# A change to a kernel

A Trainium2 kernel in raw Bass. Each change is traced through the code before it is run; then its result is given, and at the end why.

## The inputs

From the reference program:

~~~python
kernel_name = 'mk_decoder_preln_d1_seqx_r2_f2cef7'
~~~

The reference program's inputs, by name, type and shape:

~~~text
x: float32 [8, 224, 512]
ctx_1024: float32 [8, 750, 512]
mask_1x1xSxS2_fk0: float32 [1, 1, 224, 750]
L0_attn_qkv_w: float32 [1536, 512]
L0_attn_proj_w: float32 [512, 512]
L0_attn_proj_b: float32 [512]
L0_attn_curvature: float32 [1, 4, 1, 1]
L0_xattn_Wq: float32 [512, 512]
L0_xattn_bq: float32 [512]
L0_xattn_Wk: float32 [512, 512]
L0_xattn_bk: float32 [512]
L0_xattn_Wv: float32 [512, 512]
L0_xattn_bv: float32 [512]
L0_xattn_Wo: float32 [512, 512]
L0_xattn_bo: float32 [512]
L0_ffn_w_q: float32 [512, 2048]
L0_ffn_bn_gamma: float32 [2048]
L0_ffn_bn_beta: float32 [2048]
L0_ffn_keys: float32 [8, 128, 2, 128]
L0_ffn_down_embed: float32 [16384, 512]
L0_ffn_up_embed: float32 [16384, 512]
~~~

## The kernel

This version passes the check below. Parts that the changes do not touch are left out, as marked.

~~~python
from contextlib import ExitStack
import concourse.bass as bass
from concourse import mybir
F32 = mybir.dt.float32
U32 = mybir.dt.uint32
ALU = mybir.AluOpType
ACT = mybir.ActivationFunctionType
AX_X = mybir.AxisListType.X
B, S, D = 8, 224, 512
SC = 750
H, HD = 16, 32
N_SDPA, N_HYP, N_COS = 6, 4, 6
N_DOT = N_SDPA + N_COS
HEADS = (*range(N_SDPA), *range(N_SDPA + N_HYP, H), *range(N_SDPA, N_SDPA + N_HYP))
P = 128
KC = D // P
TT = 112
NT = S // TT
CT, NC = 125, SC // 125
HC = SC // 2
HB = 3 * TT
NU = NT * H
HYW = TT + S
LN_EPS = 1e-5
NEG = -3.0e38
SQRT_HD = float(HD) ** 0.5
# ... lines 27 to 33 left out
        self.sem, self.per = sem, per
    def at(self, b, n):
        return b * self.per + n
def self_units():
    return ([(t, h) for t in range(NT) for h in range(N_DOT)]
            + [(t, h) for t in range(NT) for h in range(N_DOT, H)])
UNITS = self_units()
N_SDOT = NT * N_DOT
def build_attention(nc, a, x2_dram):
    with ExitStack() as ctx:
        def sb(name, shape, dt=F32):
            return ctx.enter_context(nc.sbuf_tensor(name, shape, dt))
        def psum(name, shape):
            return ctx.enter_context(nc.psum_tensor(name, shape, F32))
        def sem(name):
            return ctx.enter_context(nc.semaphore(name))
        def steps(name, per):
            return Steps(sem(name), per)
# ... lines 52 to 60 left out
        bq = sb("bq", [P, KC])
        bk = sb("bk", [P, KC])
        rot_cos = sb("rot_cos", [TT, NT, HD])
        rot_sin = sb("rot_sin", [TT, NT, HD])
        curv = sb("curv", [P, N_HYP])
# ... lines 66 to 68 left out
        causal = sb("causal", [TT, HYW])
        half = sb("half", [TT, 40])
        minus_half = sb("minus_half", [TT, NT])
        neg_curv = sb("neg_curv", [P, N_HYP])
        inv_curv = sb("inv_curv", [P, N_HYP])
        root_inv_curv = sb("root_inv_curv", [P, N_HYP])
        norm_add = sb("norm_add", [TT, N_COS + N_HYP])
        factor = sb("factor", [TT, 2 * NT, H])
        x_in = sb("x_in", [TT, NT, D])
        ctx_t = sb("ctx_t", [P, KC, SC])
        k_t = sb("k_t", [P, KC, SC])
        v_c = sb("v_c", [CT, NC, D])
        x_b = sb("x_b", [TT, NT, D])
        x_n = sb("x_n", [TT, NT, D])
        act_t = sb("act_t", [P, KC, S])
        stats = sb("stats", [TT, NT, 6])
        mean_var = sb("mean_var", [TT, NT, 2])
        var_eps = sb("var_eps", [TT, NT])
        rstd = sb("rstd", [TT, NT])
        qk = sb("qk", [TT, 2 * NT, D + P])
# ... lines 89 to 97 stand in the diff
        room = prob[:].rearrange("p i n -> p (i n)")
        rot_a = room[:, 0:2 * D].rearrange("p (i n) -> p i n", i=2)
        rot_b = room[:, 2 * D:4 * D].rearrange("p (i n) -> p i n", i=2)
        squares = neg_s[:, 0:2, 0:(N_COS + N_HYP) * HD]
        prob_t = sb("prob_t", [P, 2, 2 * HB])
        row_sum = sb("row_sum", [TT, NU])
        inv_sum = sb("inv_sum", [NU, TT])
# ... lines 105 to 112 stand in the diff
        ps_o = [psum(f"ps_o{i}", [P, 512]) for i in range(2)]
        passed_dve = sem("passed_dve")
        passed_pool = sem("passed_pool")
        weights_in = sem("weights_in")
        tables_in = sem("tables_in")
        x_loaded = steps("x_loaded", 16)
        ctx_loaded = steps("ctx_loaded", 16)
        consts = sem("consts")
        pool_consts = sem("pool_consts")
# ... lines 122 to 127 left out
        k_done = steps("k_done", 2 * KC)
        k_ready = steps("k_ready", 2 * KC)
        qkv_done = steps("qkv_done", 3 * NT)
        rot_parts = steps("rot_parts", 2 * NT)
        rot_ready = steps("rot_ready", 2 * NT)
        vs_ready = steps("vs_ready", NT)
        sq_ready = steps("sq_ready", 2 * NT)
        sq_used = steps("sq_used", 2 * NT)
        sums_ready = steps("sums_ready", 1)
# ... lines 137 to 143 stand in the diff
        hyp_sq_ready = steps("hyp_sq_ready", 1)
        hyp_root_ready = steps("hyp_root_ready", 1)
        hyp_sum_ready = steps("hyp_sum_ready", 1)
        hyp_ln_ready = steps("hyp_ln_ready", 1)
        s_done = steps("s_done", N_SDOT)
        s_shifted = steps("s_shifted", NU)
        p_ready = steps("p_ready", NU)
        p_tr = steps("p_tr", NU)
        pt_ready = steps("pt_ready", NU)
        pv_done = steps("pv_done", NU)
        sum_tr = steps("sum_tr", 2)
        inv_ready = steps("inv_ready", 2)
        inv_spread_done = steps("inv_spread_done", 2 * NT)
        proj_done = steps("proj_done", 2 * NT)
        x1_ready = steps("x1_ready", NT)
        x1b_ready = steps("x1b_ready", 1)
# ... lines 160 to 166 stand in the diff
        cp_ready = steps("cp_ready", NU)
        cp_tr = steps("cp_tr", 2 * NU)
        cpt_ready = steps("cpt_ready", 2 * NU)
        cpv_done = steps("cpv_done", NU)
        x2_ready = steps("x2_ready", NT)
        x2_stored = steps("x2_stored", 16)
        def out_t(t, h):
            return ps_o[t][HD * (h % 4):HD * (h % 4 + 1), (h // 4) * TT:(h // 4 + 1) * TT]
# ... lines 175 to 181 left out
        def _(sp):
            def weight(dst, src):
                sp.dma_start(dst[:], src.rearrange("(c p) n -> p c n", p=P)).then_inc(weights_in, 16)
            sp.dma_start(x_in[:], batch_of(x_v, 0)).then_inc(x_loaded.sem, 16)
            sp.dma_start(ctx_t[:], batch_of(ctx_v, 0)).then_inc(ctx_loaded.sem, 16)
            for dst, src in ((w_k, "wk"), (w_qkv, "w_qkv_t"), (w_v, "wv"), (w_proj, "w_proj_t"), (w_q, "wq"),
                             (w_o, "wo")):
                weight(dst, a[src])
# ... lines 190 to 196 left out
        def _(pe):
            def k_group(b, g, n):
                c, part = g // 2, g % 2
                for kc in range(KC):
                    mm = nc.tensor.matmul(bank[n % 4][:, 0:HC], w_k[:, kc, c * P:(c + 1) * P],
                                          ctx_t[:, kc, part * HC:(part + 1) * HC],
                                          start=(kc == 0), stop=(kc == KC - 1))
                mm.then_inc(k_done.sem, 1)
            def act_transpose(b, t):
                for c in range(KC):
                    mm = nc.tensor.transpose(ps_t[t][:, c * TT:(c + 1) * TT], x_n[:, t, c * P:(c + 1) * P],
                                             ident[0:TT, 0:TT])
                mm.then_inc(act_tr.sem, 1)
            def spread_sums(b, k):
                pe.wait_ge(inv_ready.sem, inv_ready.at(b, k + 1))
                for t in range(NT):
                    for c in range(KC):
                        mm = nc.tensor.matmul(ps_t[t][:, c * TT:(c + 1) * TT], head_rows[:, t * KC + c, :], inv_sum[:],
                                              start=True, stop=True)
                    mm.then_inc(inv_spread_done.sem, 1)
            def project(out, w, t, done):
                for kc in range(KC):
                    mm = nc.tensor.matmul(out[0:TT, :], act_t[:, kc, t * TT:(t + 1) * TT], w[:, kc, :],
                                          start=(kc == 0), stop=(kc == KC - 1))
                mm.then_inc(done.sem, 1)
            def v_group(b, j):
                if j >= 4:
                    pe.wait_ge(v_ready.sem, v_ready.at(b, j - 3))
                for kc in range(KC):
                    mm = nc.tensor.matmul(bank[j % 4][0:CT, :], ctx_t[:, kc, j * CT:(j + 1) * CT], w_v[:, kc, :],
                                          start=(kc == 0), stop=(kc == KC - 1))
                mm.then_inc(v_done.sem, 1)
            pe.wait_ge(weights_in, 16 * 6)
            pe.wait_ge(pool_consts, 3)
            with pe.Fori(0, B) as b:
# ... lines 232 to 237 left out
                for j in range(3 * NT):
                    t, part = j // 3, j % 3
                    if part == 0:
# ... lines 241 to 245 left out
                    for kc in range(KC):
                        mm = nc.tensor.matmul(bank[j % 4][0:TT, :], act_t[:, kc, t * TT:(t + 1) * TT],
                                              w_qkv[:, kc, part * D:(part + 1) * D],
                                              start=(kc == 0), stop=(kc == KC - 1))
                    mm.then_inc(qkv_done.sem, 1)
                for g, last in zip(range(4, 8), ((vs_ready, 1), (rot_parts, 3), (rot_parts, 4), (vs_ready, 2))):
                    pe.wait_ge(last[0].sem, last[0].at(b, last[1]))
                    k_group(b, g, g + 2)
                for g in range(3 * NT):
# ... lines 255 to 285 stand in the diff
                    if u >= 2:
                        pe.wait_ge(pt_ready.sem, pt_ready.at(b, u - 1))
                    for j in range(t + 1):
                        mm = nc.tensor.transpose(ps_t[u % 2][0:TT, j * TT:(j + 1) * TT],
                                                 prob[:, u % 3, j * TT:(j + 1) * TT], ident[0:TT, 0:TT])
                    mm.then_inc(p_tr.sem, 1)
                def weigh(u):
                    t, h = UNITS[u]
                    pe.wait_ge(pt_ready.sem, pt_ready.at(b, u + 1))
                    for j in range(t + 1):
                        mm = nc.tensor.matmul(out_t(t, h), v_s[:, j, h * HD:(h + 1) * HD],
                                              prob_t[0:TT, u % 2, j * TT:(j + 1) * TT], start=(j == 0), stop=(j == t))
                    mm.then_inc(pv_done.sem, 1)
# ... lines 299 to 307 left out
                nc.tensor.transpose(ps_t[0][0:NU, 0:TT], row_sum[:], ident[0:TT, 0:TT]).then_inc(sum_tr.sem, 1)
# ... lines 309 to 317 left out
                    pe.wait_ge(xn_ready.sem, xn_ready.at(b, NT + t + 1))
                    act_transpose(b, t)
                pe.wait_ge(act_ready.sem, act_ready.at(b, 3 * NT))
                pe.wait_ge(v_ready.sem, v_ready.at(b, NC))
                for c in range(KC):
                    for kc in range(KC):
                        mm = nc.tensor.matmul(bank[c][:, 0:S], w_q[:, kc, c * P:(c + 1) * P], act_t[:, kc, :],
                                              start=(kc == 0), stop=(kc == KC - 1))
# ... lines 326 to 337 stand in the diff
                    for i in range(2):
                        if u >= 1:
                            pe.wait_ge(cpt_ready.sem, cpt_ready.at(b, 2 * u - 1 + i))
                        for j in range(3):
                            o = (3 * i + j) * CT
                            mm = nc.tensor.transpose(ps_t[i][0:CT, j * TT:(j + 1) * TT], prob[:, u % 3, o:o + CT],
                                                     ident[0:TT, 0:TT])
                        mm.then_inc(cp_tr.sem, 1)
                def cross_weigh(u):
                    t, h = u // H, u % H
                    for j in range(NC):
                        if j % 3 == 0:
                            pe.wait_ge(cpt_ready.sem, cpt_ready.at(b, 2 * u + j // 3 + 1))
                        mm = nc.tensor.matmul(out_t(t, h), v_c[:, j, h * HD:(h + 1) * HD],
# ... lines 352 to 358 stand in the diff
                    if 3 <= u < NU + 3:
                        cross_turn(u - 3)
                    if u >= 4:
                        cross_weigh(u - 4)
                nc.tensor.transpose(ps_t[0][0:NU, 0:TT], row_sum[:], ident[0:TT, 0:TT]).then_inc(sum_tr.sem, 1)
                spread_sums(b, 1)
                for t in range(NT):
                    pe.wait_ge(act_ready.sem, act_ready.at(b, 3 * NT + t + 1))
                    project(ps_o[t], w_o, t, proj_done)
        @block.vector
        def _(dve):
            dve.wait_ge(tables_in, 16 * 9)
            nc.vector.tensor_scalar(mask_bias[:], mask[:], -1.0, 1.0, ALU.mult, ALU.add)
# ... lines 372 to 376 left out
            nc.vector.tensor_scalar(neg_curv[:], curv[:], -1.0, None, ALU.mult)
            nc.vector.reciprocal(inv_curv[:], curv[:])
            nc.vector.drain()
            nc.vector.tensor_scalar(mask_bias[:], mask_bias[:], -1.0e10, None, ALU.mult)
# ... lines 381 to 383 left out
            def norm(b, src, k):
                for t in range(NT):
                    nc.vector.bn_stats(stats[:, t, :], src[:, t, :])
# ... lines 387 to 390 left out
                nc.vector.tensor_scalar(var_eps[:], mean_var[:, :, 1], LN_EPS, None, ALU.add)\
                    .then_inc(var_ready.sem, 1)
                dve.wait_ge(rstd_ready.sem, rstd_ready.at(b, k + 1))
                for t in range(NT):
                    nc.vector.tensor_scalar(x_n[:, t, :], src[:, t, :], mean_var[:, t, 0:1], rstd[:, t:t + 1],
                                            ALU.subtract, ALU.mult).then_inc(xn_ready.sem, 1)
            def act_out(b, k, t):
                dve.wait_ge(act_tr.sem, act_tr.at(b, NT * k + t + 1))
                nc.vector.tensor_copy(act_t[:, :, t * TT:(t + 1) * TT],
                                      ps_t[t][:, 0:KC * TT].rearrange("p (c n) -> p c n", c=KC))\
                    .then_inc(act_ready.sem, 1)
            def v_out(b, j):
                dve.wait_ge(v_done.sem, v_done.at(b, j + 1))
                nc.vector.tensor_tensor(v_c[:, j, :], bank[j % 4][0:CT, :], bv[0:CT, :], ALU.add)\
                    .then_inc(v_ready.sem, 1)
            def inverses(b, k):
                dve.wait_ge(sum_tr.sem, sum_tr.at(b, k + 1))
                nc.vector.reciprocal(inv_sum[:], ps_t[0][0:NU, 0:TT]).then_inc(inv_ready.sem, 1)
            def outputs(b, k):
                for t in range(NT):
                    dve.wait_ge(inv_spread_done.sem, inv_spread_done.at(b, NT * k + t + 1))
                    nc.vector.tensor_copy(inv_spread[:, t, :], ps_t[t][:, 0:KC * TT])
                nc.vector.drain()
                for t in range(NT):
                    nc.vector.tensor_tensor(act_t[:, :, t * TT:(t + 1) * TT],
                                            ps_o[t][:, 0:KC * TT].rearrange("p (c n) -> p c n", c=KC),
                                            inv_spread[:, t, :].rearrange("p (c n) -> p c n", c=KC), ALU.mult)\
                        .then_inc(act_ready.sem, 1)
            with dve.Fori(0, B) as b:
# ... lines 420 to 423 left out
                for r in range(2 * NT):
                    t, part = r // 2, r % 2
                    j = 3 * t + part
# ... lines 427 to 429 left out
                    src = bank[j % 4][0:TT, :].rearrange("p (h s d) -> p h s d", h=H, s=2)
                    parts = rot_b[:, part, :].rearrange("p (h s d) -> p h s d", h=H, s=2)
                    nc.vector.tensor_tensor(rot_a[:, part, :].rearrange("p (h d) -> p h d", h=H),
                                            bank[j % 4][0:TT, :].rearrange("p (h d) -> p h d", h=H),
                                            spread(rot_cos[:, t, :], 1, H), ALU.mult)
                    for s in range(2):
                        last = nc.vector.tensor_tensor(parts[:, :, s, :], src[:, :, 1 - s, :],
                                                       spread(rot_sin[:, t, s * HD // 2:(s + 1) * HD // 2], 1, H),
                                                       ALU.mult)
                    last.then_inc(rot_parts.sem, 1)
                for r in range(2 * NT):
                    dve.wait_ge(sq_ready.sem, sq_ready.at(b, r + 1))
                    nc.vector.tensor_reduce(sums[:, r, :], squares[:, r % 2, :].rearrange("p (h d) -> p h d", d=HD),
                                            AX_X, ALU.add).then_inc(sq_used.sem, 1)
                nc.vector.drain()
                nc.vector.tensor_tensor(sums[:], sums[:], spread(norm_add[:], 1, 2 * NT), ALU.add)\
# ... lines 446 to 448 left out
                times = qk[:, :, D:].rearrange("p r (h d) -> p r h d", d=HD)
                nc.vector.tensor_copy(times[:, 0:2 * NT:2, :, 0], norms[:, 0:2 * NT:2, N_COS:])
                nc.vector.tensor_scalar(times[:, 1:2 * NT:2, :, 0], norms[:, 1:2 * NT:2, N_COS:], -1.0, None, ALU.mult)
                nc.vector.drain()
                nc.vector.reciprocal(factor[:, :, N_SDPA:N_DOT], sums[:, :, 0:N_COS])
                nc.vector.drain()
                nc.vector.tensor_scalar(factor[:, 0:2 * NT:2, N_SDPA:N_DOT], factor[:, 0:2 * NT:2, N_SDPA:N_DOT],
                                        SQRT_HD, None, ALU.mult)
                nc.vector.drain()
                for r in range(2 * NT):
                    view = qk[:, r, 0:D].rearrange("p (h d) -> p h d", h=H)
                    nc.vector.tensor_tensor(view, view, spread(factor[:, r, :], 2, HD), ALU.mult)\
# ... lines 461 to 472 stand in the diff
                    dve.wait_ge(hyp_done.sem, hyp_done.at(b, g + 1))
                    nc.vector.tensor_scalar(arg[:, hh, t * TT:t * TT + nk], bank[hh][0:TT, 0:nk],
                                            neg_curv[0:TT, hh:hh + 1], 1.0 + 1e-7, ALU.mult, ALU.max)\
                        .then_inc(arg_ready.sem, 1)
                def shift(u):
                    t, h = UNITS[u]
                    nk, off = (t + 1) * TT, t * TT
                    if u < N_SDOT:
                        dve.wait_ge(s_done.sem, s_done.at(b, u + 1))
                        src = bank[u % 4][0:TT, 0:nk]
                    else:
                        src = hyp[:, h - N_DOT, off:off + nk]
# ... lines 485 to 487 left out
                    nc.vector.tensor_tensor_reduce(neg_s[:, u % 3, 0:nk], src, causal[:, off:off + nk], -1.0, 3.4e38,
                                                   ALU.add, ALU.min, neg_max[:, u:u + 1]).then_inc(s_shifted.sem, 1)
                def turned(u):
                    t, h = UNITS[u]
                    nk = (t + 1) * TT
                    dve.wait_ge(p_tr.sem, p_tr.at(b, u + 1))
                    if u >= 2:
                        dve.wait_ge(pv_done.sem, pv_done.at(b, u - 1))
                    nc.vector.tensor_copy(prob_t[0:TT, u % 2, 0:nk], ps_t[u % 2][0:TT, 0:nk])\
                        .then_inc(pt_ready.sem, 1)
# ... lines 498 to 515 stand in the diff
                    if u >= 3:
                        turned(u - 3)
                dve.wait_ge(pv_done.sem, pv_done.at(b, NU))
                inverses(b, 0)
                for j in range(NC // 2):
                    v_out(b, j)
                outputs(b, 0)
                dve.wait_ge(xb_ready.sem, xb_ready.at(b, 1))
                dve.wait_ge(x2_stored.sem, x2_stored.at(b, 16))
                for t in range(NT):
                    dve.wait_ge(proj_done.sem, proj_done.at(b, t + 1))
                    nc.vector.tensor_tensor(x1[:, t, :], ps_o[t][0:TT, :], x_b[:, t, :], ALU.add)\
                        .then_inc(x1_ready.sem, 1)
                nc.vector.drain()
                norm(b, x1, 1)
                for j in range(NC // 2, NC):
# ... lines 532 to 537 stand in the diff
                    if u >= 3:
                        dve.wait_ge(cp_ready.sem, cp_ready.at(b, u - 2))
                    nc.vector.scalar_tensor_tensor(neg_s[:, u % 3, :].rearrange("p (i n) -> p i n", i=2),
                                                   ps_s[u % 2][0:TT, :, 0:HC], 1.0 / SQRT_HD,
                                                   mask[:, t, :].rearrange("p (i n) -> p i n", i=2),
                                                   ALU.mult, ALU.mult).then_inc(cs_masked.sem, 1)
                def shifted(u):
                    t = u // H
                    dve.wait_ge(cs_masked.sem, cs_masked.at(b, u + 1))
                    dve.sem_inc(passed_dve, 1)
                    nc.vector.tensor_tensor_reduce(neg_s[:, u % 3, :], neg_s[:, u % 3, :], mask_bias[:, t, :], -1.0, 3.4e38,
                                                   ALU.add, ALU.min, neg_max[:, u:u + 1]).then_inc(cs_shifted.sem, 1)
# ... lines 550 to 557 left out
                for t in range(NT):
                    dve.wait_ge(proj_done.sem, proj_done.at(b, NT + t + 1))
                    nc.vector.tensor_tensor(x2[:, t, :], ps_o[t][0:TT, :], x_b[:, t, :], ALU.add)\
                        .then_inc(x2_ready.sem, 1)
        @block.scalar
        def _(act):
            for dst, src in ((mask, a["mask"].rearrange("(t p) s -> p t s", p=TT)),
                             (curv, a["curv"]), (rot_cos, a["rot_cos"].rearrange("(t p) d -> p t d", p=TT)),
                             (rot_sin, a["rot_sin"].rearrange("(t p) d -> p t d", p=TT)),
                             (bk, a["bk"]), (bq, a["bq"]),
                             (proj_b, a["proj_b"].partition_broadcast(P)), (bv, a["bv"].partition_broadcast(P)),
                             (bo, a["bo"].partition_broadcast(P))):
                act.dma_start(dst[:], src).then_inc(tables_in, 16)
            act.sem_inc(x2_stored.sem, 16)
            act.wait_ge(consts, 1)
            nc.scalar.activation(root_inv_curv[:], inv_curv[:], ACT.Sqrt)
            def k_out(b, g, n):
                act.wait_ge(k_done.sem, k_done.at(b, g + 1))
                c, part = g // 2, g % 2
                nc.scalar.activation(k_t[:, c, part * HC:(part + 1) * HC], bank[n % 4][:, 0:HC], ACT.Identity,
                                     bias=bk[:, c:c + 1]).then_inc(k_ready.sem, 1)
            nc.scalar.drain().then_inc(consts, 1)
            with act.Fori(0, B) as b:
                for g in range(4):
                    k_out(b, g, g)
                for t in range(NT):
                    j = 3 * t + 2
                    act.wait_ge(qkv_done.sem, qkv_done.at(b, j + 1))
# ... lines 586 to 610 stand in the diff
                        act.wait_ge(cp_tr.sem, cp_tr.at(b, 2 * u - 4))
                    nc.scalar.activation(prob[:, u % 3, :], neg_s[:, u % 3, :], ACT.Exp, bias=neg_max[:, u:u + 1],
                                         scale=-1.0, accum_out=row_sum[:, u:u + 1]).then_inc(cp_ready.sem, 1)
                def cross_turned(u):
                    for i in range(2):
                        act.wait_ge(cp_tr.sem, cp_tr.at(b, 2 * u + i + 1))
                        if u >= 2 and i == 0:
                            act.wait_ge(cpv_done.sem, cpv_done.at(b, u - 1))
                        nc.scalar.copy(prob_t[0:CT, u % 2, i * HB:(i + 1) * HB], ps_t[i][0:CT, 0:HB])\
                            .then_inc(cpt_ready.sem, 1)
                for u in range(NU + 3):
                    if u >= 3:
                        cross_turned(u - 3)
                    if u < NU:
                        cross_exp(u)
                act.wait_ge(x2_ready.sem, x2_ready.at(b, NT))
                act.dma_start(batch_of(x2_v, b), x2[:]).then_inc(x2_stored.sem, 16)
            act.wait_ge(x2_stored.sem, 16 * (B + 1))
        @block.gpsimd
# ... lines 630 to 635 stand in the diff
                                    pattern=[[-1, P]], channel_multiplier=1).then_inc(pool_consts, 1)
            nc.gpsimd.affine_select(out=head_rows[:].rearrange("r k (g d) -> r k g d", d=HD),
                                    in_=head_rows[:].rearrange("r k (g d) -> r k g d", d=HD),
                                    compare_op=ALU.not_equal, fill=1.0, base=0,
                                    pattern=[[-4, NT * KC], [-1, 4], [0, HD]], channel_multiplier=1)
            nc.gpsimd.affine_select(out=causal[:, 0:TT], in_=causal[:, 0:TT], compare_op=ALU.is_ge, fill=NEG, base=0,
                                    pattern=[[-1, TT]], channel_multiplier=1)
            nc.gpsimd.affine_select(out=causal[:, TT:], in_=causal[:, TT:], compare_op=ALU.is_ge, fill=NEG, base=TT,
                                    pattern=[[-1, S]], channel_multiplier=1).then_inc(pool_consts, 1)
            pool.wait_ge(consts, 2)
            with pool.Fori(0, B) as b:
# ... lines 647 to 650 left out
                nc.gpsimd.tensor_tensor(x_b[:], x_in[:], spread(proj_b[0:TT, :], 1, NT), ALU.add)\
                    .then_inc(xb_ready.sem, 1)
                for r in range(2 * NT):
                    pool.wait_ge(rot_parts.sem, rot_parts.at(b, r + 1))
                    nc.gpsimd.tensor_tensor(qk[:, r, 0:D], rot_a[:, r % 2, :], rot_b[:, r % 2, :], ALU.add)\
                        .then_inc(rot_ready.sem, 1)
                    pool.wait_ge(rot_ready.sem, rot_ready.at(b, r + 1))
                    if r >= 2:
                        pool.wait_ge(sq_used.sem, sq_used.at(b, r - 1))
                    heads = qk[:, r, N_SDPA * HD:D]
                    nc.gpsimd.tensor_tensor(squares[:, r % 2, :], heads, heads, ALU.mult).then_inc(sq_ready.sem, 1)
                pool.wait_ge(sums_ready.sem, sums_ready.at(b, 1))
                nc.gpsimd.tensor_tensor(norms[:].rearrange("p r h -> p (r h)"), sums[:].rearrange("p r h -> p (r h)"),
# ... lines 664 to 670 stand in the diff
HF = 8
KD = 128
NK = 128
TOP = 8
NF = 2 * HF
TOK = B * S
NTF = TOK // P
QC = 4
QN = TOK // QC
TPB = 4
# ... lines 681 to 693 left out
def build_queries(nc, a, x2_dram, xn_all, top_val, top_idx, ident):
    with ExitStack() as ctx:
        def sb(name, shape, dt=F32):
            return ctx.enter_context(nc.sbuf_tensor("q_" + name, shape, dt))
        def psum(name, shape):
            return ctx.enter_context(nc.psum_tensor("q_" + name, shape, F32))
        def sem(name):
            return ctx.enter_context(nc.semaphore("q_" + name))
# ... lines 702 to 747 left out
        def _(sp):
# ... lines 749 to 753 left out
            k_v = a["keys_t"].rearrange("p (f n) -> f p n", n=NK)
            def block_in(f, s):
                src = w_v[bass.ds(f, 1)].rearrange("o p c n -> (o p) c n")
                sp.dma_start(w_q[:, s], src).then_inc(w_loaded[s], 16)
                src = k_v[bass.ds(f, 1)].rearrange("o p n -> (o p) n")
                sp.dma_start(keys[:, s], src).then_inc(w_loaded[s], 16)
# ... lines 760 to 770 left out
        def _(pool):
# ... lines 772 to 787 left out
            def second(f, s):
                pool.wait_ge(best_done, f + 3)
                for dst, src in ((top_val, best), (top_idx, best_at)):
                    last = nc.gpsimd.tensor_copy(dst[:, bass.ds(f, 1), 0:NTF, :].rearrange("p o n k -> p (o n) k"),
                                                 src[:, s])
                last.then_inc(best_kept, 1)
            in_turn(pool, first, second)
        @block.tensor
        def _(pe):
            pe.sem_inc(turned, 2)
            pe.sem_inc(sims_done, 1)
            with pe.Fori(0, NTF // 2) as i:
                for s in range(2):
                    pe.wait_ge(normed, 2 * i + s + 1)
                    pe.wait_ge(turned_out, 2 * i + s + 1)
                    for c in range(KC):
                        mm = nc.tensor.transpose(ps_q[s][:, c * P:(c + 1) * P], xn[:, s, c * P:(c + 1) * P], ident[:])
                    mm.then_inc(turned, 1)
            def first(f, s):
                half = f // 2 if isinstance(f, int) else None
                pe.wait_ge(w_loaded[s], 32 * (half + 1) if half is not None else (f - s) * 16 + 32)
                for c in range(QC):
                    if not isinstance(f, int) or f > 0:
                        pe.wait_ge(q_ready, QC * f - QC + c + 1)
                    for kc in range(KC):
                        mm = nc.tensor.matmul(ps_q[c][:, 0:QN], w_q[:, s, kc, :], xn_t[:, kc, c * QN:(c + 1) * QN],
                                              start=(kc == 0), stop=(kc == KC - 1))
                    mm.then_inc(q_done, 1)
            def second(f, s):
                pe.wait_ge(q_ready, QC * f + QC)
                for i in range(NTF):
                    if i % TPB == 0:
                        pe.wait_ge(sims_ready, n_banks * f + i // TPB + 1)
                    mm = nc.tensor.matmul(ps_m[i // TPB][:, (i % TPB) * NK:(i % TPB + 1) * NK],
                                          q_t[:, s, i * P:(i + 1) * P], keys[:, s, :], start=True, stop=True)
                mm.then_inc(sims_done, 1)
# ... lines 824 to 826 left out
        def _(dve):
            with dve.Fori(0, NTF // 2) as i:
                for s in range(2):
# ... lines 830 to 834 left out
                    nc.vector.tensor_scalar(var_eps[:], mean_var[:, 1:2], LN_EPS, None, ALU.add).then_inc(var_ready, 1)
# ... lines 836 to 838 left out
                    nc.vector.tensor_scalar(xn[:, s, :], x_in[:, s, :], mean_var[:, 0:1], rstd[:], ALU.subtract,
                                            ALU.mult).then_inc(normed, 1)
            def first(f, s):
# ... lines 842 to 847 left out
                nc.vector.tensor_scalar(var_eps[:], mean_var[:, 1:2], BN_EPS, None, ALU.add).then_inc(bn_var, 1)
                dve.wait_ge(bn_rstd, f + 1)
                nc.vector.tensor_tensor(scale[:, s:s + 1], rstd[:], gamma[:, bass.ds(f, 1)], ALU.mult)
                nc.vector.drain()
                nc.vector.tensor_tensor(shift[:, s:s + 1], mean_var[:, 0:1], scale[:, s:s + 1], ALU.mult)
# ... lines 853 to 855 left out
            def second(f, s):
# ... lines 857 to 862 left out
                for i in range(NTF):
                    last = nc.vector.max_index(best_at[:, s, i, :], best[:, s, i, :], sims[:, s, i * P:(i + 1) * P])
                last.then_inc(best_done, 1)
# ... lines 866 to 869 left out
        def _(act):
            act.sem_inc(turned_out, 2)
            act.sem_inc(sims_ready, n_banks)
            with act.Fori(0, NTF // 2) as i:
                for s in range(2):
                    act.wait_ge(turned, 2 * i + s + 1 + 2)
                    nc.scalar.copy(xn_t[:, :, bass.ds((2 * i + s) * P, P)],
                                   ps_q[s][:].rearrange("p (c n) -> p c n", c=KC)).then_inc(turned_out, 1)
            def first(f, s):
# ... lines 879 to 881 left out
                for c in range(QC):
                    nc.scalar.activation(q_t[:, s, c * QN:(c + 1) * QN], ps_q[c][:, 0:QN], ACT.Identity,
                                         bias=shift[:, s:s + 1], scale=scale[:, s:s + 1]).then_inc(q_ready, 1)
            def second(f, s):
                act.wait_ge(sims_done, f + 2)
                act.wait_ge(best_done, f + 1)
                for k in range(n_banks):
                    n = min(TPB, NTF - k * TPB) * NK
                    nc.scalar.copy(sims[:, s, k * TPB * NK:k * TPB * NK + n], ps_m[k][:, 0:n])\
                        .then_inc(sims_ready, 1)
            in_turn(act, first, second)
def build_experts(nc, a, x2_dram, out, xn_all, top_val, top_idx, ident):
    with ExitStack() as ctx:
        def sb(name, shape, dt=F32):
            return ctx.enter_context(nc.sbuf_tensor("e_" + name, shape, dt))
        def psum(name, shape):
            return ctx.enter_context(nc.psum_tensor("e_" + name, shape, F32))
        def sem(name):
            return ctx.enter_context(nc.semaphore("e_" + name))
        HALF = HF // 2
        rows = sb("rows", [P, HALF, TOP, 2 * D])
# ... lines 903 to 915 left out
        at = sb("at", [P, HF, TOP], U32)
# ... lines 917 to 958 left out
        def _(pool):
            nc.gpsimd.iota(eight[:], [[1, TOP]], channel_multiplier=0, allow_small_or_imprecise_dtypes=True)\
                .then_inc(iota_ready, 1)
            with pool.Fori(0, NTF) as t:
                for half in range(2):
# ... lines 964 to 969 left out
                    for g in range(HALF):
                        pool.wait_ge(rows_used, HF * t + HALF * half + g + 1)
                        pool.sem_inc(passed, 1)
                        for k in range(TOP):
                            pool.indirect_dma_start(
                                rows[:, g, k, :], None, table[:, :],
# ... lines 976 to 978 left out
        def _(dve):
            def choose(t):
                def of(top, half):
                    return top[:, half * HF:(half + 1) * HF, bass.ds(t, 1), :].rearrange("p h o k -> p h (o k)")
                nc.vector.tensor_tensor(pair[:], spread(of(top_val, 0), 3, TOP), spread(of(top_val, 1), 2, TOP), ALU.add)
# ... lines 984 to 998 left out
                for half in range(2):
# ... lines 1000 to 1003 left out
                    nc.vector.tensor_tensor(match[:], match[:], spread(of(top_idx, half), 2, TOP), ALU.mult)
                    nc.vector.drain()
                    nc.vector.tensor_reduce(chosen[:, half, :], match[:].rearrange("p h k j -> p (h k) j"), AX_X,
                                            ALU.add)
                nc.vector.drain()
                here = idx_all[:, bass.ds(t, 1), :].rearrange("p o k -> p (o k)")
                nc.vector.scalar_tensor_tensor(here, chosen[:, 0, :], float(NK), chosen[:, 1, :], ALU.mult, ALU.add)\
                    .then_inc(idx_ready, 2)
                dve.wait_ge(soft_out, t + 1)
                nc.vector.tensor_reduce(soft_sum[:], soft[:], AX_X, ALU.add)
                nc.vector.drain()
                nc.vector.reciprocal(soft_sum[:], soft_sum[:])
                nc.vector.drain()
                nc.vector.tensor_tensor(gate_all[:, bass.ds(t, 1), :].rearrange("p o (h k) -> p (o h) k", k=TOP),
                                        soft[:], spread(soft_sum[:], 2, TOP), ALU.mult)
                nc.vector.drain()
            def weights(t, n):
                s = n % 2
                dve.wait_ge(tanh_ready, HF * t + n + 1)
                nc.vector.scalar_tensor_tensor(tanh[:, s, :], tanh[:, s, :], 1.0, hidden[:, s, :], ALU.add, ALU.mult)
                nc.vector.drain()
                nc.vector.scalar_tensor_tensor(weight[:, s, :], tanh[:, s, :], 0.5,
                                               gate_all[:, bass.ds(t, 1), n * TOP:(n + 1) * TOP]
                                               .rearrange("p o k -> p (o k)"), ALU.mult, ALU.mult)\
# ... lines 1028 to 1030 left out
            with dve.Fori(0, NTF) as t:
                nc.vector.tensor_copy(x_t[:], xn_all[:, bass.ds(t, 1), :].rearrange("p o d -> p (o d)"))
                nc.vector.drain()
                for n in range(HF):
                    g, s = n % HALF, n % 2
                    dve.wait_ge(rows_in[g], (2 * t + n // HALF) * (16 * TOP) + 16 * TOP)
                    for k in range(TOP):
                        if k == TOP // 2:
                            nc.vector.drain()
                        nc.vector.tensor_tensor_reduce(product[:, k % (TOP // 2), :], rows[:, g, k, 0:D], x_t[:], 1.0, 0.0, ALU.mult,
                                                       ALU.add, hidden[:, s, k:k + 1])
# ... lines 1042 to 1044 left out
                    nc.vector.scalar_tensor_tensor(cubic[:, s, :], hidden[:, s, :], 0.044715, hidden[:, s, :],
                                                   ALU.mult, ALU.mult)
                    nc.vector.drain()
                    nc.vector.scalar_tensor_tensor(cubic[:, s, :], cubic[:, s, :], 1.0, hidden[:, s, :], ALU.add,
                                                   ALU.mult).then_inc(cubic_ready, 1)
# ... lines 1050 to 1055 left out
                nc.vector.tensor_tensor(out_t[:], ps_out[:], x2_t[:], ALU.add).then_inc(out_ready, 1)
        @block.scalar
        def _(act):
# ... lines 1059 to 1063 left out
            with act.Fori(0, NTF) as t:
                for n in range(HF):
# ... lines 1066 to 1073 left out
                    for k in range(TOP):
                        last = nc.scalar.activation(diag[:, s, k, :], ident[:], ACT.Copy, scale=weight[:, s, k:k + 1])
                        last.then_inc(diag_ready, 1)
        @block.tensor
        def _(pe):
            pe.sem_inc(rows_used, HALF)
            pe.sem_inc(out_ready, 1)
            with pe.Fori(0, NTF) as t:
                pe.wait_ge(out_ready, t + 1)
                pe.sem_inc(passed, 1)
                for n in range(HF):
                    for k in range(TOP):
                        pe.wait_ge(diag_ready, PICK * t + n * TOP + k + 1)
                        mm = nc.tensor.matmul(ps_out[:], diag[:, n % 2, k, :], rows[:, n % HALF, k, D:],
                                              start=(n + k == 0), stop=(n * TOP + k == PICK - 1))
                    mm.then_inc(rows_used, 1)
def build(nc, a, out):
    x2_dram = nc.dram_tensor("x2_dram", [TOK, D], F32, kind="Internal").ap()
    build_attention(nc, a, x2_dram)
    with ExitStack() as ctx:
        def sb(name, shape):
            return ctx.enter_context(nc.sbuf_tensor(name, shape, F32))
# ... lines 1096 to 1099 left out
        with ExitStack() as setup:
            ready = setup.enter_context(nc.semaphore("ident_ready"))
            block = setup.enter_context(nc.Block())
            @block.gpsimd
            def _(pool):
                nc.gpsimd.memset(ident[:], 0.0).then_inc(ready, 1)
                pool.wait_ge(ready, 1)
# ... lines 1107 to 1110 left out
def kernel(**inputs):
# ... lines 1112 to 1115 left out
    rows = np.concatenate([np.arange(h * HD, (h + 1) * HD) for h in HEADS])
    qkv = inputs["L0_attn_qkv_w"].reshape(3, D, D)[:, rows, :].reshape(3 * D, D)
    half = HD // 2
    freqs = np.outer(np.arange(S, dtype=np.float32),
                     1.0 / 10000.0 ** (np.arange(0, HD, 2, dtype=np.float32) / HD)).astype(np.float32)
    cos, sin = np.cos(freqs).astype(np.float32), np.sin(freqs).astype(np.float32)
    arrays = {
        "x": inputs["x"],
        "ctx_t": inputs["ctx_1024"].transpose(0, 2, 1),
        "mask": inputs["mask_1x1xSxS2_fk0"].reshape(S, SC),
        "w_qkv_t": qkv.T,
        "w_proj_t": inputs["L0_attn_proj_w"][:, rows].T,
        "proj_b": inputs["L0_attn_proj_b"],
        "curv": np.broadcast_to(inputs["L0_attn_curvature"].reshape(1, N_HYP), (P, N_HYP)),
# ... lines 1130 to 1132 left out
        "wo": inputs["L0_xattn_Wo"], "bq": inputs["L0_xattn_bq"].reshape(KC, P).T, "bk": inputs["L0_xattn_bk"].reshape(KC, P).T,
# ... lines 1134 to 1137 left out
        "keys_t": inputs["L0_ffn_keys"].transpose(3, 2, 0, 1).reshape(KD, NF * NK),
# ... lines 1139 to 1143 left out
    out = nc.dram_tensor("out_0", (B, S, D), mb.dt.float32, kind="ExternalOutput").ap()
    build(nc, aps, out)
    return run(nc, [{"in_" + k: v for k, v in arrays.items()}], core_ids=[0]).results[0]["out_0"]
~~~

## The check

Each version is built for the chip and then run in the instruction-level simulator with its race detector on. The run must end, and the outputs must be finite and agree with the reference within bounds. A version can fail by a data race, a semaphore race, a deadlock, NaN or inf, wrong values, a read of memory that it has not written, or a refusal by the build. The simulator fills memory that was never written with NaN and refuses most reads of bytes that still belong to an earlier tile.

## Change 1, to the kernel above

~~~diff
--- before.py
+++ after.py
@@ -89,9 +89,11 @@
         sums = sb("sums", [TT, 2 * NT, N_COS + N_HYP])
         norms = sb("norms", [TT, 2 * NT, N_COS + N_HYP])
         v_s = sb("v_s", [TT, NT, D])
-        qk_t = sb("qk_t", [P, 2, KC + 1, S])
-        arg = sb("arg", [TT, N_HYP, HYW])
-        hyp = sb("hyp", [TT, N_HYP, HYW])
+        keys_t = sb("keys_t", [P, KC + 1, S])
+        q_m = sb("q_m", [P, H + N_HYP, S])
+        hyp_room = v_c[0:TT].rearrange("p j n -> p (j n)")
+        arg = hyp_room[:, 0:N_HYP * HYW].rearrange("p (h n) -> p h n", h=N_HYP)
+        hyp = hyp_room[:, N_HYP * HYW:2 * N_HYP * HYW].rearrange("p (h n) -> p h n", h=N_HYP)
         neg_s = sb("neg_s", [TT, 3, SC])
         neg_max = sb("neg_max", [TT, NU])
         prob = sb("prob", [TT, 3, SC])
@@ -105,8 +107,7 @@
         head_rows = sb("head_rows", [NU, NT * KC, P])
         x1 = sb("x1", [TT, NT, D])
         x2 = x1
-        q2_t = sb("q2_t", [P, KC, S])
-        inv_spread = q2_t[:].rearrange("p c s -> p (c s)").rearrange("p (t n) -> p t n", t=NT)
+        inv_spread = keys_t[:].rearrange("p c s -> p (c s)")[:, 0:NT * KC * TT].rearrange("p (t n) -> p t n", t=NT)
         ps_s = [psum(f"ps_s{i}", [P, 2, 512]) for i in range(2)]
         bank = [ps_s[0][:, 0, :], ps_s[0][:, 1, :], ps_s[1][:, 0, :], ps_s[1][:, 1, :]]
         ps_t = [psum(f"ps_t{i}", [P, 512]) for i in range(2)]
@@ -137,7 +138,8 @@
         norms_ready = steps("norms_ready", 1)
         qk_scaled = steps("qk_scaled", 2 * NT)
         qk_tr = steps("qk_tr", 3 * NT)
-        qk_ready = steps("qk_ready", 3 * NT)
+        q_turned = steps("q_turned", 2 * NT)
+        k_turned = steps("k_turned", 2 * NT)
         hyp_done = steps("hyp_done", N_HYP * NT)
         arg_ready = steps("arg_ready", N_HYP * NT)
         arg1_ready = steps("arg1_ready", 1)
@@ -160,7 +162,7 @@
         v_done = steps("v_done", NC)
         v_ready = steps("v_ready", NC)
         q2_done = steps("q2_done", KC)
-        q2_ready = steps("q2_ready", KC)
+        q2_ready = [steps(f"q2_ready{i}", KC // 2) for i in range(2)]
         cs_done = steps("cs_done", NU)
         cs_masked = steps("cs_masked", NU)
         cs_shifted = steps("cs_shifted", NU)
@@ -255,31 +257,36 @@
                     t, r = g // 3, g % 3
                     pe.wait_ge(qk_scaled.sem, qk_scaled.at(b, 2 * t + min(r, 1) + 1))
                     if g >= 2:
-                        pe.wait_ge(qk_ready.sem, qk_ready.at(b, g - 1))
+                        t0, r0 = (g - 2) // 3, (g - 2) % 3
+                        if r0 != 1:
+                            pe.wait_ge(q_turned.sem, q_turned.at(b, 2 * t0 + r0 // 2 + 1))
+                        if r0 != 0:
+                            pe.wait_ge(k_turned.sem, k_turned.at(b, 2 * t0 + r0))
                     for c in range(KC if r < 2 else 2):
                         src = qk[:, 2 * t + r, c * P:(c + 1) * P] if r < 2 else qk[:, 2 * t + c, D:D + P]
                         mm = nc.tensor.transpose(ps_t[g % 2][:, c * TT:(c + 1) * TT], src, ident[0:TT, 0:TT])
                     mm.then_inc(qk_tr.sem, 1)
-                pe.wait_ge(qk_ready.sem, qk_ready.at(b, 3 * NT))
+                pe.wait_ge(q_turned.sem, q_turned.at(b, 2 * NT))
+                pe.wait_ge(k_turned.sem, k_turned.at(b, 2 * NT))
                 pe.wait_ge(k_ready.sem, k_ready.at(b, 2 * KC))
                 for g in range(N_HYP * NT):
                     t, hh = g // N_HYP, g % N_HYP
-                    nk, rows = (t + 1) * TT, slice(HD * hh, HD * (hh + 1))
+                    nk = (t + 1) * TT
                     if g >= N_HYP:
                         pe.wait_ge(arg_ready.sem, arg_ready.at(b, g - N_HYP + 1))
                     for c in (KC - 1, KC):
-                        mm = nc.tensor.matmul(bank[hh][0:TT, 0:nk], qk_t[rows, 0, c, t * TT:(t + 1) * TT],
-                                              qk_t[rows, 1, c, 0:nk], start=(c == KC - 1), stop=(c == KC))
+                        mm = nc.tensor.matmul(bank[hh][0:TT, 0:nk], q_m[:, 4 * c + hh, t * TT:(t + 1) * TT],
+                                              keys_t[:, c, 0:nk], start=(c == KC - 1), stop=(c == KC))
                     mm.then_inc(hyp_done.sem, 1)
                 def scores(u):
                     t, h = UNITS[u]
-                    nk, hh = (t + 1) * TT, slice(HD * (h % 4), HD * (h % 4 + 1))
+                    nk = (t + 1) * TT
                     if u < 4:
                         pe.wait_ge(arg_ready.sem, arg_ready.at(b, N_HYP + u + 1))
                     else:
                         pe.wait_ge(s_shifted.sem, s_shifted.at(b, u - 3))
-                    nc.tensor.matmul(bank[u % 4][0:TT, 0:nk], qk_t[hh, 0, h // 4, t * TT:(t + 1) * TT],
-                                     qk_t[hh, 1, h // 4, 0:nk], start=True, stop=True).then_inc(s_done.sem, 1)
+                    nc.tensor.matmul(bank[u % 4][0:TT, 0:nk], q_m[:, h, t * TT:(t + 1) * TT],
+                                     keys_t[:, h // 4, 0:nk], start=True, stop=True).then_inc(s_done.sem, 1)
                 def turn(u):
                     t, h = UNITS[u]
                     pe.wait_ge(p_ready.sem, p_ready.at(b, u + 1))
@@ -326,12 +333,11 @@
                     mm.then_inc(q2_done.sem, 1)
                 def cross_scores(u):
                     t, h = u // H, u % H
-                    hh = slice(HD * (h % 4), HD * (h % 4 + 1))
                     if u >= 2:
                         pe.wait_ge(cs_masked.sem, cs_masked.at(b, u - 1))
                     for part in range(2):
-                        mm = nc.tensor.matmul(ps_s[u % 2][0:TT, part, 0:HC], q2_t[hh, h // 4, t * TT:(t + 1) * TT],
-                                              k_t[hh, h // 4, part * HC:(part + 1) * HC], start=True, stop=True)
+                        mm = nc.tensor.matmul(ps_s[u % 2][0:TT, part, 0:HC], q_m[:, h, t * TT:(t + 1) * TT],
+                                              k_t[:, h // 4, part * HC:(part + 1) * HC], start=True, stop=True)
                     mm.then_inc(cs_done.sem, 1)
                 def cross_turn(u):
                     pe.wait_ge(cp_ready.sem, cp_ready.at(b, u + 1))
@@ -352,7 +358,8 @@
                                               prob_t[0:CT, u % 2, j * TT:(j + 1) * TT], start=(j == 0),
                                               stop=(j == NC - 1))
                     mm.then_inc(cpv_done.sem, 1)
-                pe.wait_ge(q2_ready.sem, q2_ready.at(b, KC))
+                for ready in q2_ready:
+                    pe.wait_ge(ready.sem, ready.at(b, KC // 2))
                 for u in range(NU + 4):
                     if u < NU:
                         cross_scores(u)
@@ -461,12 +468,13 @@
                         .then_inc(qk_scaled.sem, 1)
                 for g in range(3 * NT):
                     t, r = g // 3, g % 3
+                    if r == 0:
+                        continue
                     dve.wait_ge(qk_tr.sem, qk_tr.at(b, g + 1))
                     cols = slice(t * TT, (t + 1) * TT)
-                    n = KC if r < 2 else 2
-                    dst = qk_t[:, r, 0:KC, cols] if r < 2 else qk_t[:, :, KC, cols]
-                    nc.vector.tensor_copy(dst, ps_t[g % 2][:, 0:n * TT].rearrange("p (c n) -> p c n", c=n))\
-                        .then_inc(qk_ready.sem, 1)
+                    dst = keys_t[:, 0:KC, cols] if r == 1 else keys_t[:, KC:, cols]
+                    src = ps_t[g % 2][:, 0:KC * TT] if r == 1 else ps_t[g % 2][:, TT:2 * TT]
+                    nc.vector.tensor_copy(dst, src.rearrange("p (c n) -> p c n", n=TT)).then_inc(k_turned.sem, 1)
                 for g in range(N_HYP * NT):
                     t, hh = g // N_HYP, g % N_HYP
                     nk = (t + 1) * TT
@@ -498,18 +506,18 @@
                 for u in range(NU + 3):
                     if u == 4:
                         dve.wait_ge(arg1_ready.sem, arg1_ready.at(b, 1))
-                        nc.vector.scalar_tensor_tensor(hyp[:], arg[:], -1.0, hyp[:], ALU.add, ALU.mult)\
+                        nc.vector.scalar_tensor_tensor(hyp, arg, -1.0, hyp, ALU.add, ALU.mult)\
                             .then_inc(hyp_sq_ready.sem, 1)
                     if u == 9:
                         dve.wait_ge(hyp_root_ready.sem, hyp_root_ready.at(b, 1))
-                        nc.vector.tensor_tensor(hyp[:], hyp[:], arg[:], ALU.add).then_inc(hyp_sum_ready.sem, 1)
+                        nc.vector.tensor_tensor(hyp, hyp, arg, ALU.add).then_inc(hyp_sum_ready.sem, 1)
                     if u == 16:
                         dve.wait_ge(hyp_ln_ready.sem, hyp_ln_ready.at(b, 1))
                         for hh in range(N_HYP):
                             nc.vector.tensor_scalar(arg[:, hh, :], hyp[:, hh, :], root_inv_curv[0:TT, hh:hh + 1], 1e-6,
                                                     ALU.mult, ALU.add)
                         nc.vector.drain()
-                        nc.vector.reciprocal(hyp[:], arg[:])
+                        nc.vector.reciprocal(hyp, arg)
                         nc.vector.drain()
                     if u < NU:
                         shift(u)
@@ -532,6 +540,13 @@
                     v_out(b, j)
                 for t in range(NT):
                     act_out(b, 1, t)
+                for c in range(1, KC, 2):
+                    dve.wait_ge(q2_done.sem, q2_done.at(b, c + 1))
+                    for i in range(4):
+                        rows = slice(HD * i, HD * (i + 1))
+                        last = nc.vector.tensor_scalar(q_m[rows, 4 * c + i, :], bank[c][rows, 0:S], bq[rows, c:c + 1],
+                                                       None, ALU.add)
+                    last.then_inc(q2_ready[1].sem, 1)
                 def masked(u):
                     t = u // H
                     dve.wait_ge(cs_done.sem, cs_done.at(b, u + 1))
@@ -586,25 +601,40 @@
                     nc.scalar.copy(v_s[:, t, :], bank[j % 4][0:TT, :]).then_inc(vs_ready.sem, 1)
                 for g in range(4, 8):
                     k_out(b, g, g + 2)
+                for g in range(3 * NT):
+                    t, r = g // 3, g % 3
+                    if r == 1:
+                        continue
+                    act.wait_ge(qk_tr.sem, qk_tr.at(b, g + 1))
+                    cols = slice(t * TT, (t + 1) * TT)
+                    for i in range(4):
+                        rows = slice(HD * i, HD * (i + 1))
+                        dst = q_m[rows, i:H:4, cols] if r == 0 else q_m[rows, H + i:H + i + 1, cols]
+                        n = KC if r == 0 else 1
+                        last = nc.scalar.copy(dst, ps_t[g % 2][rows, 0:n * TT].rearrange("p (c n) -> p c n", n=TT))
+                    last.then_inc(q_turned.sem, 1)
                 for u in range(NU):
                     t, h = UNITS[u]
                     nk = (t + 1) * TT
                     if u == 6:
                         act.wait_ge(hyp_sq_ready.sem, hyp_sq_ready.at(b, 1))
-                        nc.scalar.activation(hyp[:], hyp[:], ACT.Sqrt).then_inc(hyp_root_ready.sem, 1)
+                        nc.scalar.activation(hyp, hyp, ACT.Sqrt).then_inc(hyp_root_ready.sem, 1)
                     if u == 12:
                         act.wait_ge(hyp_sum_ready.sem, hyp_sum_ready.at(b, 1))
-                        nc.scalar.activation(hyp[:], hyp[:], ACT.Ln).then_inc(hyp_ln_ready.sem, 1)
+                        nc.scalar.activation(hyp, hyp, ACT.Ln).then_inc(hyp_ln_ready.sem, 1)
                     act.wait_ge(s_shifted.sem, s_shifted.at(b, u + 1))
                     if u >= 3:
                         act.wait_ge(p_tr.sem, p_tr.at(b, u - 2))
                     nc.scalar.activation(prob[:, u % 3, 0:nk], neg_s[:, u % 3, 0:nk], ACT.Exp,
                                          bias=neg_max[:, u:u + 1], scale=-1.0,
                                          accum_out=row_sum[:, t * H + h:t * H + h + 1]).then_inc(p_ready.sem, 1)
-                for c in range(KC):
+                for c in range(0, KC, 2):
                     act.wait_ge(q2_done.sem, q2_done.at(b, c + 1))
-                    nc.scalar.activation(q2_t[:, c, :], bank[c][:, 0:S], ACT.Identity, bias=bq[:, c:c + 1])\
-                        .then_inc(q2_ready.sem, 1)
+                    for i in range(4):
+                        rows = slice(HD * i, HD * (i + 1))
+                        last = nc.scalar.activation(q_m[rows, 4 * c + i, :], bank[c][rows, 0:S], ACT.Identity,
+                                                    bias=bq[rows, c:c + 1])
+                    last.then_inc(q2_ready[0].sem, 1)
                 def cross_exp(u):
                     act.wait_ge(cs_shifted.sem, cs_shifted.at(b, u + 1))
                     if u >= 3:
@@ -630,6 +660,7 @@
         def _(pool):
             nc.gpsimd.memset(ident[:], 0.0)
             nc.gpsimd.memset(head_rows[:], 0.0)
+            nc.gpsimd.memset(q_m[:], 0.0)
             nc.gpsimd.memset(causal[:], 0.0).then_inc(pool_consts, 1)
             pool.wait_ge(pool_consts, 1)
             nc.gpsimd.affine_select(out=ident[:], in_=ident[:], compare_op=ALU.not_equal, fill=1.0, base=0,
@@ -664,7 +695,7 @@
                                         half[:], ALU.pow).then_inc(norms_ready.sem, 1)
                 pool.wait_ge(arg_ready.sem, arg_ready.at(b, N_HYP * NT))
                 pool.sem_inc(passed_pool, 1)
-                nc.gpsimd.tensor_scalar(hyp[:], arg[:], 1.0, None, ALU.add).then_inc(arg1_ready.sem, 1)
+                nc.gpsimd.tensor_scalar(hyp, arg, 1.0, None, ALU.add).then_inc(arg1_ready.sem, 1)
                 root(1)
                 nc.gpsimd.tensor_tensor(x_b[:], x1[:], spread(bo[0:TT, :], 1, NT), ALU.add)\
                     .then_inc(x1b_ready.sem, 1)
~~~

### Trace

1. Hunks in diff order.
- `qk_t`, `arg` and `hyp` go. `keys_t` [128,5,224] and `q_m` [128,20,224] come. `arg` and `hyp` become views of `v_c`.
- `q2_t` goes, and `inv_spread` becomes a view of `keys_t`.
- Semaphore `qk_ready` splits into `q_turned` and `k_turned`, 4 per batch each.
- `q2_ready` becomes two semaphores, 2 per batch each.
- PE: new waits in the transpose loop. Hyperbolic, self and cross scores contract over 128 rows.
- DVE: skips r=0, copies only keys, computes q2 for c=1,3, and uses `hyp`/`arg` as APs.
- ACT: copies queries for r=0,2 by quadrant, and computes q2 for c=0,2.
- Pool: `memset(q_m)`, and `hyp`/`arg` as APs.

2. Space and view bounds. Removed bytes per partition: 8960 + 2·5376 + 3584 = 23296. Added: 4480 + 17920 = 22400. The total shrinks. `hyp_room` holds 6·512 = 3072 elements and the two views use 2·4·336 = 2688. `inv_spread` uses 2·4·112 = 896 of 1120. `v_c` is defined before its views. All fit.

3. Do all rows of `q_m` have a writer before PE reads 128 of them? Pool's `memset(q_m[:], 0.0)` precedes the causal memset with `.then_inc(pool_consts, 1)`. Each Pool core works in order on its own partitions, so the later completion covers it. PE has `pe.wait_ge(pool_consts, 3)`, and ACT's first write follows `qk_tr`, a PE increment made after that wait. Zeros are in place and later writes touch only each slot's own 32 rows.

4. Slot arithmetic. For r=0, `q_m[rows, i:H:4, cols]` with i=1 names slots 1,5,9,13, fed from chunks 0..3 of rows 32..63. Head h=4c+i matches `q_m[:, h, ...]` with `keys_t[:, h // 4, ...]`. For hyperbolic hh=2, c=3 reads slot 14 and c=4 reads slot 18 = H+2, which r=2 writes. The r=2 transpose puts the query in columns 0:112 and the key in 112:224. ACT takes `0:n * TT` with n=1, and DVE takes `TT:2 * TT`. Foreign rows contribute 0 times a finite key, and the old four-row-slice reads already consumed every row of the time columns. The values come out the same.

5. Transpose waits. Is each reader of ps_t[g%2] covered?
- g=2: t0=0, r0=0, so q_turned ≥ 1.
- g=3: r0=1, so k_turned ≥ 1.
- g=4: r0=2, so q_turned ≥ 2 and k_turned ≥ 2.
- g=5: t0=1, r0=0, so q_turned ≥ 3.

The final waits are 4 and 4. DVE increments at g=1,2,4,5 and ACT at g=0,2,3,5, four each. Batch b adds 4b on both sides. PE overwrites are covered and no count hangs.

6. Do the two readers meet in one bank? For g=2, PE issues two transposes into `ps_t[0]`, and `mm.then_inc(qk_tr.sem, 1)` makes it 3. ACT runs `act.wait_ge(qk_tr.sem, qk_tr.at(b, g + 1))` and reads `ps_t[g % 2][rows, 0:TT]` in four quadrants. DVE runs `dve.wait_ge(qk_tr.sem, qk_tr.at(b, g + 1))` and reads `ps_t[g % 2][:, TT:2 * TT]` on all 128 partitions. `ps_t0` is one [128,512] fp32 tensor, exactly one 2 KiB bank, so both column ranges are in the same bank × quadrants.

Neither engine waits on the other: ACT increments `q_turned` and DVE `k_turned`, and only PE waits on them. At g=2 ACT has finished g=0, because PE waited for it, and it skips g=1. DVE has only the g=1 copy. Both are released by the same increment or close to it. At g=5 the same happens in `ps_t[1]`.

The Trainium skill's PSUM page says two engines on one bank and quadrant at once raise `PSUM_COLLISION`, ScalarE read against VectorE read and disjoint columns included, with wrong data for the readers. No printed line orders this pair. Whether the detector counts two reads as a conflict is not shown in the code.

7. Is q2 guilty of the same? DVE reads `bank[1]` and `bank[3]`, ACT `bank[0]` and `bank[2]`. These are four separate 2 KiB halves of `ps_s`. PE writing bank[c+1] during a read of bank[c] also stays in another bank. `q2_ready[0]` gets c=0,2 and `q2_ready[1]` gets c=1,3, and PE waits 2b+2 on each. `cross_scores(0)` follows both. This place is clean.

8. `q_m` reuse. Cross writes follow `q2_done`, a PE increment after all self scores. Next-batch ACT writes follow `qk_tr`, after PE's cross scores and its wait on both `q2_ready`. So the DVE write and the later ACT write to slots 4..7 and 12..15 are ordered through PE.

9. `arg`/`hyp` in `v_c`. The last PE read of `v_c` in batch b-1 is `cross_weigh`. DVE's `outputs(b-1, 1)` waits for `inv_spread_done`, incremented by a later PE matmul, and matmuls complete in order. DVE's arg writes in b come after that. Pool's `hyp` write waits for all `arg_ready`, and ACT's Sqrt and Ln are awaited by DVE. `v_out(b,0)` writes elements 0..511 over `arg` only after the unit loop and `pv_done` at NU. The remaining reads of `arg` and `hyp` were by DVE itself: a drain follows its last `arg` read, and the `pv_done` wait at NU covers its `hyp` reads in `shift`. `v_out(b,2)` covers 1024..1535, across the arg/hyp edge at 1344, under the same closure.

10. `inv_spread` in `keys_t`. `outputs(b,0)` writes it after `inv_spread_done`, which PE issues after the self scores. The next key copy into `keys_t` is DVE's own in b+1, and `outputs(b,1)` writes and reads the view on DVE before that, with DVE drains in between. The drain between its write and read remains.

11. Operand legality. New ACT and DVE slices start at 0, 32, 64, 96 with 32 partitions, input and output in the same quadrant, as are `bq[rows, c:c+1]` scalars. DVE waited for the tables, and ACT's `bq` read is far behind `consts`. Pool touches only SBUF. PE operands start at partition 0 with K=128. Nothing is refused here.

12. Weighing. Aliases, counts, slots and zero fill all hold. The one open place is step 6: ACT and DVE reading one bank of `ps_t` after the same `qk_tr` value, at g=2 and g=5 in every batch. Its timing overlap is near certain, since a single increment releases both. The forecast is a PSUM bank conflict reported at g=2 of the first batch. The doubt is whether a read against a read is reported. If it is not, the version should pass, with the `v_c` alias as the riskiest other access, closed by the `inv_spread_done` wait.

Verdict before the run: it fails with a data race (chance of passing: 42 in 100).

### Result

The version failed with a data race.

~~~text
PsumBankConflict: PSUM bank conflict (core 0): Activation READ(ps_t0) and the earlier DVE READ(ps_t0) both use PSUM bank 4, partitions 0-31, and nothing orders them: the earlier instruction is DVE instruction #48 and engine Activation is only synchronized with DVE instructions through #44.
Prior Instruction I-1560 : DVE TensorCopy wait:S[qk_tr]>=R[DVE_tmp_1557] out=[dt.float32@keys_t_set+896:[[1120, 128], [1, 112]]] in=[dt.float32@ps_t0_set+112:[[512, 128], [1, 112]]]  update:S[k_turned]++1
Current Instruction I-2272 : ACT TensorCopy wait:S[qk_tr]>=R[Activation_tmp_2240] out=[dt.float32@q_m_set+3584:[[4480, 32], [1, 112]]] in=[dt.float32@ps_t0_set:[[512, 32], [1, 112]]] 
~~~

## Trying a fix

Step 6 found this: the message's ps_t0 reads are its g=2 pair, DVE's key copy at offset 112 and ACT's query copy, in bank 4. DVE should wait for ACT's q_turned count 2 * t + 2 when r == 2, which also orders g=5.

~~~diff
--- before.py
+++ after.py
@@ -473,4 +473,6 @@
                     dve.wait_ge(qk_tr.sem, qk_tr.at(b, g + 1))
                     cols = slice(t * TT, (t + 1) * TT)
+                    if r == 2:
+                        dve.wait_ge(q_turned.sem, q_turned.at(b, 2 * t + 2))
                     dst = keys_t[:, 0:KC, cols] if r == 1 else keys_t[:, KC:, cols]
                     src = ps_t[g % 2][:, 0:KC * TT] if r == 1 else ps_t[g % 2][:, TT:2 * TT]
~~~

At g=2 and g=5 DVE now reads only after ACT's four quadrant copies. ACT waits there for qk_tr alone, and PE reaches both groups with k_turned counts that DVE gave at r == 1 or earlier, so no cycle forms. ACT's later increments follow the counted ones, so the new wait is no semaphore race. The remaining risk is a second fault hidden behind the first, most likely in the v_c views or around left-out lines. Chance of passing: 88 in 100.

The patched version passed the check.

The run confirms the wait at `r == 2`. The patched version was not run on a chip. This is a cure: it adds the one missing order at g=2 and g=5, and gives up the overlap of DVE's key-time copy with ACT's query-time copies there. The forecast's "k_turned counts that DVE gave at r == 1 or earlier" include one from an r=2 copy: g=4, before g=5, waits for count 2, which DVE's g=2 copy gives. That copy waits only for PE's and ACT's work at g=2, so no cycle follows.

## Why change 1 failed

The deciding rule is in the message and in the Trainium skill's PSUM page: accesses by two engines to one bank and quadrant need an order, read against read included. Before the change DVE alone copied these transposes out, with one `tensor_copy` reading both column ranges, so there were no two reads to order.

A chip is exposed too: the page reports mostly wrong data for colliding ScalarE and VectorE reads. Whether these two short reads overlap in time was not run.

The trace in hindsight. The forecast was right, and by the right cause. Step 6 decided it. Its doubt whether a read against a read is reported is settled: it is. Its second place, g=5 in `ps_t[1]`, follows from the same code but is not in the message; the patched version orders it by the same line.

Recounted, the byte totals of step 2, the waits and four increments on each semaphore in step 5, and the view edge at 1344 in step 9 hold. Step 12's "near certain" timing overlap is unsupported: the shared `qk_tr` value shows only that nothing orders the two reads, and DVE may still be in its g=1 copy when that value arrives.

Steps 9 and 10 cite `outputs(b,1)`, whose call is in left-out lines. For step 9, the printed DVE wait on `proj_done` gives the same order. Step 11's remark that the `bq` read is "far behind `consts`" rests on partly left-out increments.

To carry over. When one engine's evacuation of a PSUM tile is split between ScalarE and VectorE, list the readers of each bank and quadrant and look for a wait between them, direct or through another engine. Disjoint columns and a shared producer semaphore do not order two reads.
